# A change to a kernel

A Trainium2 kernel in raw Bass. Each change is traced through the code before it is run; then its result is given, and at the end why.

## The inputs

From the reference program:

~~~python
kernel_name = 'mk_seq_postln_d1_jaxref_r8_66d5f3'
~~~

The reference program's inputs, by name, type and shape:

~~~text
L0_attn_x: float32 [2, 2048, 128]
L0_attn_ln_gamma: float32 [128]
L0_attn_ln_beta: float32 [128]
L0_attn_in_proj_w: float32 [512, 128]
L0_attn_conv_w: float32 [256, 1, 4]
L0_attn_conv_b: float32 [256]
L0_attn_x_proj_w: float32 [96, 256]
L0_attn_dt_proj_w: float32 [256, 64]
L0_attn_dt_proj_b: float32 [256]
L0_attn_A_log: float32 [256, 16]
L0_attn_D: float32 [256]
L0_attn_out_proj_w: float32 [128, 256]
L0_ffn_Wg: float32 [128, 8]
L0_ffn_bg: float32 [8]
L0_ffn_W1: float32 [8, 128, 512]
L0_ffn_b1: float32 [8, 512]
L0_ffn_W2: float32 [8, 512, 128]
L0_ffn_b2: float32 [8, 128]
~~~

## The kernel

This version passes the check below. Parts that the changes do not touch are left out, as marked.

~~~python
from contextlib import ExitStack
import concourse.bass as bass
from concourse import mybir
ALU = mybir.AluOpType
ACT = mybir.ActivationFunctionType
BF16 = mybir.dt.bfloat16
F32 = mybir.dt.float32
U32 = mybir.dt.uint32
AX_X = mybir.AxisListType.X
P = 128
B, L, D = 2, 2048, 128
DI, N, RANK, TAPS = 256, 16, 64, 4
E, H = 8, 512
T = 512
UNITS = B * L // T
TT = T // P
HALVES = DI // P
CH = P // N
ORDER = (0, 2, 1, 3)
QUADS = 8
STEPS = 4 * QUADS
HK = H // P
XP = RANK + 2 * N
NTOK = B * L
MAXT = 2 * NTOK // P + E - 1
ROOM = NTOK // P
REGION = ROOM + 1
ROWS = 2 * NTOK + 2 * E * P
WIDE = 132
K_PARTS = {"base": E, "thresholds": ROOM, "numbers": MAXT, "lane": E, "one8": E, "idc": TT, "spare": 2 * E, "fold": 4 * 32}
K_AT = {}
CONSTS = 0
# ... lines 33 to 35 left out
def fill_order():
    order = [(w, 0) for w in ("T", "u0", "u1", "x", "dt0", "dt1", "c")] + [(w, 1) for w in ("T", "u0", "u1", "z0", "z1")]
    order += [("x", 1), ("dt0", 1), ("dt1", 1), ("T", 2), ("c", 1)] + [(w, 2) for w in ("u0", "u1", "z0", "z1", "x")]
    for j in range(1, UNITS):
        late, early = j + 1 < UNITS, j + 2 < UNITS
        order += [(w, j + 1) for w in ("dt0", "dt1", "c") if late]
        order += [("ranks", j - 2)] if j >= 2 else []
        order += [(w, j + 2) for w in ("T", "u0") if early]
        order += [("out", j - 1)]
        order += [(w, j + 2) for w in ("u1", "z0", "z1") if early]
        order += [("xn", j - 1), ("logits", j - 1)]
        order += [("x", j + 2)] if early else []
    last = UNITS - 1
    return order + [("ranks", last - 1), ("out", last), ("xn", last), ("logits", last), ("ranks", last)]
FILLS = fill_order()
KEPT_BUSY = {3: (4, "dt1", 1), 15: (3, "out", -1), 19: (6, "u1", 2), 23: (3, "z0", 2), 25: (4, "xn", -1), 27: (6, "xn", -1)}
DRAINED_BY_DVE = {(w, u) for w in ("out", "logits", "ranks") for u in range(UNITS)} | {("T", 1), ("u0", 1)}
def fill_of(u, what):
    return FILLS.index((what, u))
def drains_up_to(f):
    by_dve = FILLS[f] in DRAINED_BY_DVE
    return by_dve, sum((w in DRAINED_BY_DVE) == by_dve for w in FILLS[:f + 1])
def mamba_moe(nc, consts, bcsel, du_d, xs, results, x, ln_gamma, ln_beta, in_proj_w, conv_w, conv_b, x_proj_w,
              dt_proj_w, dt_proj_b, A_log, Dskip, out_proj_w, Wg, bg, W1, b1, W2, b2, out):
    with ExitStack() as ctx:
        def sb(name, shape, dt=F32):
            return ctx.enter_context(nc.sbuf_tensor(name, shape, dt))
        def sem(name):
            return ctx.enter_context(nc.semaphore(name))
        def index(entry, engine, most):
            return nc.values_load(entry, engines=(engine,), min_val=0, max_val=most,
                                  skip_runtime_bounds_check_because="the tables are made on the chip within these bounds")
        def after(eng, semaphore, value):
            if value > 0:
                eng.wait_ge(semaphore, value)
        ident = sb("ident", [P, P])
# ... lines 72 to 95 left out
        def const(name):
            return kc[:, K_AT[name][0]:K_AT[name][1]]
# ... lines 98 to 101 left out
        xin = [sb(f"xin{r}", [P, TT, D]) for r in range(4)]
        bst = sb("bst", [P, TT, 6])
        mv = sb("mv", [P, TT, 2])
        minus_half = sb("minus_half", [P, TT])
# ... lines 106 to 130 left out
        wxp_raw = scratch[0:XP, 1536:1792]
        wdt_raw = scratch[:, 1792:1920].rearrange("p (h r) -> p h r", h=HALVES)
        wout_raw = scratch[:, 1920:2176]
        alog_raw = scratch[0:32, 2176:2304]
        alog_nc = scratch[0:32, 2304:2432]
        b1_raw = scratch[0:32, 2432:2560]
        yg = sb("yg", [P, HALVES, T])
        res = sb("res", [P, TT, D])
        cst = sb("cst", [P, TT, 6])
        cmv = sb("cmv", [P, TT, 2])
        cveps = sb("cveps", [P, TT])
        crstd = sb("crstd", [P, TT])
        cnmean = sb("cnmean", [P, TT])
        cnmr = sb("cnmr", [P, TT])
        xn = [sb(f"xn{b}", [P, TT, WIDE]) for b in range(B)]
        xnT = sb("xnT", [P, T])
        lg = sb("lg", [P, TT, E])
        top = sb("top", [P, TT, 8])
        topi = sb("topi", [P, TT, 8], U32)
# ... lines 150 to 200 left out
        bank = [ctx.enter_context(nc.psum_tensor(f"bank{i}", [P, 512], F32)) for i in range(8)]
# ... lines 202 to 227 left out
        s_fd = sem("front_bank_drained_by_act")
# ... lines 229 to 251 left out
        s_bu0 = sem("first_inflow_done_by_tile")
        s_bu = sem("inflow_done")
        s_sc = sem("scan_done")
        s_st = sem("state_kept")
        s_hc = sem("hc_done")
        s_y = sem("y_added")
        s_yd = sem("y_gated")
        s_cst = sem("ln1_stats")
        s_cag = sem("ln1_aggr")
        s_crs = sem("ln1_rstd")
        s_xn = sem("xn_done")
        s_top = sem("top_found")
        s_ti = sem("top_indexed")
        s_exs = sem("ex_shifted")
        s_oh = sem("one_hots")
        s_tk = sem("taken_done")
        s_gex = sem("gate_exp")
        s_es = sem("exp_sum")
        s_er = sem("exp_recip")
# ... lines 271 to 300 left out
        def tile_of(q, j):
            return 16 * (q // 4) + 4 * j + q % 4
        def drained(eng, f):
            by_dve, n = drains_up_to(f)
            eng.wait_ge(s_fv if by_dve else s_fd, n)
        block = ctx.enter_context(nc.Block())
        @block.sync
        def _(sp):
            def load_x(u):
                if u >= 4:
                    drained(sp, fill_of(u - 4, "out"))
                sp.dma_start(xin[u % 4][:], x[u % 2, bass.ds(u // 2 * T, T), :].rearrange("(t p) d -> p t d", p=P))\
                    .then_inc(s_x[u % 4], 16)
# ... lines 314 to 324 left out
            def store_du(u):
                sp.wait_ge(s_du, 2 * u + 2)
                after(sp, s_bu, QUADS * (u - 1) - 1)
                for j in range(4):
                    sp.dma_start(du_d[u % 2].rearrange("h m c (j t) -> j (m c) h t", j=4)[j],
                                 du[32 * j:32 * j + 32, :, :]).then_inc(s_duw[u % 2], 16)
            def store_second_half():
                sp.wait_ge(s_du, 2)
                for j in range(4):
                    sp.dma_start(du_d[0, 1].rearrange("m c (j t) -> j (m c) t", j=4)[j], du[32 * j:32 * j + 32, 1, :])\
                        .then_inc(s_duw[0], 16)
            def store_first_half(j):
                sp.wait_ge(s_du, 1)
                sp.dma_start(du_d[0, 0].rearrange("m c (j t) -> j (m c) t", j=4)[j], du[32 * j:32 * j + 32, 0, :])\
                    .then_inc(s_duw0[j], 16)
            def spread_first_du(j):
                sp.wait_ge(s_duw0[j], 16)
                sp.dma_start(flow[0][:, j, :], du_d[0, 0, 0, :, T * j:T * j + T].unsqueeze(0).broadcast_to([N, CH, T]))\
                    .then_inc(s_dul0[j], 16)
# ... lines 344 to 399 left out
            def load_w1(n):
                e = index(etab[0:1, n:n + 1], mybir.EngineType.SP, E - 1)
                after(sp, e_h, n - 3)
                sp.dma_start(w1r[n % 4], W1.rearrange("e d h -> (e d) h")[bass.ds(e * P, P), :]).then_inc(e_w[n % 4], 16)
            def load_tile(n):
                r = index(rtab[0:1, n:n + 1], mybir.EngineType.SP, E * REGION + E - 1)
                after(sp, e_xT, n - 7)
                after(sp, e_ob, n - 7)
                sp.dma_start(xg[:, n % 8, :], xs[bass.ds(r * P, P), :]).then_inc(e_g[n % 8], 16)
# ... lines 409 to 421 left out
            def load_sum(u):
                for k in range(2):
                    sp.dma_start(ycomb[u][:, k], results[bass.ds(NTOK * k + T * u, T), :]
                                 .rearrange("(p t) d -> p t d", p=P)).then_inc(c_in[u], 16)
            def store(u):
                sp.wait_ge(s_fin, u + 1)
                sp.dma_start(out[u % 2, bass.ds(u // 2 * T, T), :].rearrange("(p t) d -> p t d", p=P),
                             final[u % 4]).then_inc(s_out[u % 4], 16)
# ... lines 430 to 440 left out
        def _(pool):
            chain = [0]
            def link(ins):
                chain[0] += 1
                ins.then_inc(s_k, 1)
                pool.wait_ge(s_k, chain[0])
# ... lines 447 to 449 left out
            link(nc.gpsimd.memset(minus_half[:], -0.5))
            def rsqrt(ve, rs, nm, product, moments, eps, done, u):
                nc.gpsimd.tensor_scalar(ve[:], moments[:, :, 1], eps, None, ALU.add).then_inc(done, 1)
                nc.gpsimd.tensor_scalar(nm[:], moments[:, :, 0], -1.0, None, ALU.mult).then_inc(done, 1)
                pool.wait_ge(done, 4 * u + 2)
                nc.gpsimd.tensor_tensor(rs[:], ve[:], minus_half[:], ALU.pow).then_inc(done, 1)
                pool.wait_ge(done, 4 * u + 3)
                nc.gpsimd.tensor_tensor(product[:], nm[:], rs[:], ALU.mult).then_inc(done, 1)
            def front_rstd(u):
                pool.wait_ge(s_fag, u + 1)
                after(pool, s_xh, u)
                rsqrt(veps, rstd, nmean, nmr, mv, 1e-6, s_frs, u)
            def back_rstd(u):
                pool.wait_ge(s_cag, u + 1)
                after(pool, s_xn, u)
                rsqrt(cveps, crstd, cnmean, cnmr, cmv, 1e-5, s_crs, u)
            def relu_plus_exp(u):
                pool.wait_ge(s_e, u + 2)
                drained(pool, fill_of(u, "dt1"))
                nc.gpsimd.tensor_tensor(relu[:], relu[:], rest[:], ALU.add).then_inc(s_rl, 1)
            def first_relu_plus_exp():
                for h in range(HALVES):
                    pool.wait_ge(s_e, h + 1)
                    drained(pool, fill_of(0, ("dt0", "dt1")[h]))
                    ins = nc.gpsimd.tensor_tensor(relu[:, h, :], relu[:, h, :], rest[:, h, :], ALU.add)
                ins.then_inc(s_rl, 1)
            def times_c(Q, pair):
                u, q = Q // QUADS, Q % QUADS
                pool.wait_ge(s_sc, 4 * Q + 2 * pair + 2)
                after(pool, s_y, Q - 1)
                if q == 0 and pair == 0:
                    drained(pool, fill_of(u, "c"))
                two = slice(pair, 4, 2)
                nc.gpsimd.tensor_tensor(hc[:, Q % 2, two, :], hs[:, Q % 2, two, :],
                                        Crep[u % 3][:].unsqueeze(1).broadcast_to([P, 2, T]), ALU.mult).then_inc(s_hc, 1)
            def less_negative(u):
                pool.wait_ge(s_neg, u)
                nc.gpsimd.tensor_tensor(delta[u % 2][:], relu[:], rest[:], ALU.subtract).then_inc(s_dl, 2)
            def delta_u(u):
                pool.wait_ge(s_dl, 2 * u + 2)
                nc.gpsimd.tensor_tensor(du[:], delta[u % 2][:], uc[u % 3], ALU.mult).then_inc(s_du, 2)
            def shift_ex(u):
                pool.wait_ge(s_top, u + 1)
                nc.gpsimd.tensor_tensor(ex[:], top[:], top[:, :, 0:1].broadcast_to([P, TT, E]), ALU.subtract)\
                    .then_inc(s_exs, 1)
            def mask_ranks(u):
                pool.wait_ge(s_rk, u + 1)
                for k in range(2):
                    ins = nc.gpsimd.tensor_tensor(masked[:, k], oh[:, k], rank[:], ALU.mult)
                ins.then_inc(s_ma, 1)
            def places(u):
                pool.wait_ge(s_pf, u + 1)
                nc.gpsimd.tensor_copy(pos[u % 2][:], posf[:]).then_inc(s_po, 1)
            def tag_rows(u):
                pool.wait_ge(s_xn, u + 1)
                pool.wait_ge(s_er, u + 1)
                pool.wait_ge(s_ti, u + 1)
                row = xn[u % 2]
                nc.gpsimd.tensor_scalar(row[:, :, D], idc, float(T * u), None, ALU.add).then_inc(s_row, 1)
                nc.gpsimd.tensor_copy(row[:, :, D + 1], topi[:, :, 0]).then_inc(s_row, 1)
                nc.gpsimd.tensor_tensor(row[:, :, D + 2], ex[:, :, 0], erec[:], ALU.mult).then_inc(s_row, 1)
                nc.gpsimd.tensor_tensor(second[:], ex[:, :, 1], erec[:], ALU.mult).then_inc(s_row, 1)
                pool.wait_ge(s_row, 5 * u + 4)
                nc.gpsimd.tensor_tensor(row[:, :, D + 3], second[:], row[:, :, D + 2], ALU.subtract).then_inc(s_row, 1)
            def list_rows(u, n):
                if n == 0:
                    pool.wait_ge(s_po, u + 1)
                    pool.wait_ge(s_row, 5 * u + 5)
                    nc.gpsimd.tensor_tensor(carrier[:, u:u + 1], one8[:, 0:1], one8[:, 0:1], ALU.mult)
                nc.gpsimd.indirect_dma_start(
                    out=xs, out_offset=bass.IndirectOffsetOnAxis(ap=pos[u % 2][:, n:n + 1], axis=0),
                    in_=xn[u % 2][:, n % TT, :], in_offset=None).then_inc(s_scat[u % 2], 16)
            def host(j):
                late = j + 1 < UNITS
                for slot in range(2 * QUADS):
# ... lines 525 to 539 left out
                            mask_ranks(j - 2)
                        if slot == 6:
                            places(j - 2)
                            tag_rows(j - 2)
                        if slot in (11, 12, 13, 14):
                            first_row = 2 * (11, 12, 13, 14).index(slot)
                            list_rows(j - 2, first_row)
                            list_rows(j - 2, first_row + 1)
                    if slot == 8 and j >= 1:
                        back_rstd(j - 1)
            front_rstd(0)
            front_rstd(1)
            pool.wait_ge(s_zero, 8)
            for p in range(4):
                rows = sel[32 * p:32 * p + 32, p % 2, :, :].rearrange("r m (n c) -> r m n c", c=CH)
                link(nc.gpsimd.affine_select(out=rows, in_=rows, compare_op=ALU.not_equal, fill=1.0, base=0,
                                             pattern=[[-CH, 4], [0, N], [-1, CH]], channel_multiplier=1))
            link(nc.gpsimd.memset(below[:], 1.0))
            link(nc.gpsimd.affine_select(out=below[:], in_=below[:], compare_op=ALU.is_gt, fill=0.0, base=0,
                                         pattern=[[1, P]], channel_multiplier=-1))
            for b in range(B):
                link(nc.gpsimd.memset(xn[b][:], 0.0))
            link(nc.gpsimd.memset(fills[:], 0.0))
            link(nc.gpsimd.memset(fillb[:], 0.0))
            pool.wait_ge(s_w2, 64)
            nc.gpsimd.tensor_copy(fills[:, :, D], spare[:, 0:E]).then_inc(s_idle, 1)
            nc.gpsimd.tensor_copy(fills[:, :, D + 1], lane).then_inc(s_idle, 1)
            nc.gpsimd.tensor_copy(fillb[:, :, D], spare[:, E:2 * E]).then_inc(s_idle, 1)
            nc.gpsimd.tensor_copy(fillb[:, :, D + 1], lane[:, E - 1:E].broadcast_to([P, E])).then_inc(s_idle, 1)
            first_relu_plus_exp()
            for j in range(UNITS):
                host(j)
            last = UNITS - 1
            shift_ex(last - 1)
# ... lines 574 to 587 left out
            def scatter(n):
                pool.wait_ge(e_id, n + 1)
                pool.wait_ge(e_ob, n + 1)
                nc.gpsimd.tensor_tensor(carrier[:, UNITS + n:UNITS + n + 1], one8[:, 0:1], one8[:, 0:1], ALU.mult)
                nc.gpsimd.indirect_dma_start(
                    out=results, out_offset=bass.IndirectOffsetOnAxis(ap=idn[:, n % 8:n % 8 + 1], axis=0),
                    in_=ybuf[:, n % 8, :], in_offset=None).then_inc(e_sc[n % 8], 16)
            for n in range(MAXT):
                scatter(n)
            for u in range(UNITS):
                pool.wait_ge(s_fe2, 2 * u + 2)
                after(pool, s_fin, u - 3)
                nc.gpsimd.tensor_tensor(frstd[u % 4][:], fveps[u % 4][:], minus_half[:], ALU.pow).then_inc(s_fr2, 1)
                pool.wait_ge(s_fr2, 2 * u + 1)
                nc.gpsimd.tensor_tensor(fnmr[u % 4][:], fnmean[u % 4][:], frstd[u % 4][:], ALU.mult).then_inc(s_fr2, 1)
        @block.tensor
        def _(pe):
            def idle(times):
                for _ in range(times):
                    nc.tensor.matmul(bank[5][:], ones[:], idle_rhs[:])
# ... lines 608 to 628 left out
            def front_bank(u, what):
                f = fill_of(u, what)
                if f >= 2:
                    drained(pe, f - 2)
                return fbank[f % 2]
            def xhat_T(u):
                o = front_bank(u, "T")
                pe.wait_ge(s_xh, u + 1)
                for t in range(TT):
                    ins = nc.tensor.transpose(o[:, P * t:P * t + P], xhat[:, t, :], ident[:])
                ins.then_inc(s_ff, 1)
# ... lines 640 to 650 left out
            def proj_z(u, h):
                o = front_bank(u, ("z0", "z1")[h])
                nc.tensor.matmul(o[:], wzT[:, h, :], hT[u % 2][:, TAPS - 1:]).then_inc(s_ff, 1)
            def late_weights():
                pe.wait_ge(s_w, 64)
                pe.wait_ge(s_al, 1)
                for h in range(HALVES):
                    nc.tensor.transpose(bank[2][:, P * h:P * h + P], wout_raw[:, P * h:P * h + P], ident[:])
                nc.tensor.transpose(bank[3][:, 0:32], alog_nc, ident[0:32, 0:32])
                nc.tensor.transpose(bank[3][:, 32:64], b1_raw, ident[0:32, 0:32]).then_inc(s_pT, 1)
            def first_z(h):
                pe.wait_ge(s_pe, 3)
                nc.tensor.matmul(dbank[h][:], wzT[:, h, :], hT[0][:, TAPS - 1:]).then_inc(s_z0, 1)
            def proj_x(u, hs_):
                o = fbank[fill_of(u, "x") % 2]
                if 0 in hs_:
                    front_bank(u, "x")
                    if u:
                        pe.wait_ge(s_silu, u + 1)
                    else:
                        drained(pe, fill_of(0, "u0"))
                        drained(pe, fill_of(0, "u1"))
                for h in hs_:
                    ins = nc.tensor.matmul(o[0:XP, :], wxpT[:, h, :], uc[u % 3][:, h, :], start=(h == 0), stop=(h == 1))
                if 1 in hs_:
                    ins.then_inc(s_ff, 1)
            def spread_c(u):
                o = front_bank(u, "c")
                drained(pe, fill_of(u, "x"))
                nc.tensor.matmul(o[:], bcs[:, 1, :], xdbl[u % 2][:]).then_inc(s_ff, 1)
            def proj_dt(u, h):
                o = front_bank(u, ("dt0", "dt1")[h])
                drained(pe, fill_of(u, "x"))
                nc.tensor.matmul(o[:], wdtT[:, h, :], xdbl[u % 2][:]).then_inc(s_ff, 1)
            def spread_b(u):
                drained(pe, fill_of(u, "x"))
                after(pe, s_bu, QUADS * u - 1)
                nc.tensor.matmul(Brep[:], bcs[:, 0, :], xdbl[u % 2][:]).then_inc(s_br, 1)
            def spread_pair(R):
                u, r = R // (STEPS // 2), R % (STEPS // 2)
# ... lines 691 to 703 left out
            def add_states(Q):
                u, q = Q // QUADS, Q % QUADS
                pe.wait_ge(s_hc, 2 * Q + 2)
                if q % 4 == 0:
                    after(pe, s_yd, 2 * u + q // 4)
                for j in range(4):
                    ins = nc.tensor.matmul(ybank[32 * j:32 * j + 32, :], fold[:, q % 4, :], hc[:, Q % 2, j, :],
                                           start=(q % 4 == 0), stop=(q % 4 == 3))
                ins.then_inc(s_y, 1)
            def add_skip(u, h):
                nc.tensor.matmul(ybank[:], skip[:, h, :], uc[u % 3][:, h, :], start=False, stop=False)
            def out_proj(u, ts):
                mbank = fbank[fill_of(u, "out") % 2]
                if 0 in ts:
                    front_bank(u, "out")
                    pe.wait_ge(s_yd, 2 * u + 2)
                for t in ts:
                    for h in range(HALVES):
                        ins = nc.tensor.matmul(mbank[:, P * t:P * t + P], yg[:, h, P * t:P * t + P], woutT[:, h, :],
                                               start=(h == 0), stop=(h == 1))
                if TT - 1 in ts:
                    ins.then_inc(s_ff, 1)
            def xn_T(u):
                o = front_bank(u, "xn")
                pe.wait_ge(s_xn, u + 1)
                for t in range(TT):
                    ins = nc.tensor.transpose(o[:, P * t:P * t + P], xn[u % 2][:, t, 0:D], ident[:])
                ins.then_inc(s_ff, 1)
            def logits(u):
                o = front_bank(u, "logits")
                drained(pe, fill_of(u, "xn"))
                for t in range(TT):
                    ins = nc.tensor.matmul(o[:, E * t:E * t + E], xnT[:, P * t:P * t + P], wg_sb[:])
                ins.then_inc(s_ff, 1)
            def keep_busy(newest, times):
                drained(pe, newest - 1)
                for _ in range(times):
                    nc.tensor.matmul(fbank[(newest + 1) % 2][:], ones[:], idle_rhs[:])
            def ranks(u):
                o = front_bank(u, "ranks")
                pe.wait_ge(s_tk, u + 1)
                for t in range(TT + 1):
                    oo = o[:, E * t:E * t + E]
                    for s in range(t):
                        ins = nc.tensor.matmul(oo, ones[:], taken[:, s, :], start=(s == 0), stop=(t == TT and s == TT - 1))
                    if t < TT:
                        nc.tensor.matmul(oo, below[:], taken[:, t, :], start=(t == 0), stop=True)
                ins.then_inc(s_ff, 1)
            def host(j):
                late, early = j + 1 < UNITS, j + 2 < UNITS
                for g in range(STEPS):
# ... lines 755 to 785 left out
                    if g == 16:
                        out_proj(j - 1, (2, 3))
                    if early:
                        if g in (17, 18, 20, 21):
                            conv_u(j + 2, 1, ((17, 18, 20, 21).index(g),))
                        if g == 22:
                            proj_z(j + 2, 0)
                        if g == 24:
                            proj_z(j + 2, 1)
                    if g == 25:
                        xn_T(j - 1)
                    if g == 28:
                        logits(j - 1)
                    if early:
                        if g == 29:
                            proj_x(j + 2, (0,))
                        if g == 30:
                            proj_x(j + 2, (1,))
                    if late and g == 31:
                        spread_b(j + 1)
                    if early and g in KEPT_BUSY:
                        times, what, ahead = KEPT_BUSY[g]
                        keep_busy(fill_of(j + ahead, what), times)
            def first_host(g):
                if g == 2:
                    conv_u(1, 0, (0, 1, 2, 3))
                if g == 3:
                    conv_u(1, 1, (0, 1, 2, 3))
                if g == 4:
                    proj_z(1, 0)
                if g == 5:
                    proj_z(1, 1)
                if g == 8:
                    proj_x(1, (0,))
                if g == 9:
                    proj_x(1, (1,))
                if g == 10:
                    proj_dt(1, 0)
                if g == 12:
                    proj_dt(1, 1)
                if g == 13:
                    xhat_T(2)
                if g == 14:
                    spread_c(1)
                    conv_u(2, 0, (0,))
                if g in (16, 17, 18):
                    conv_u(2, 0, (g - 15,))
                if g in (20, 21, 22, 24):
                    conv_u(2, 1, ((20, 21, 22, 24).index(g),))
                if g == 21:
                    add_skip(0, 0)
                if g == 25:
                    proj_z(2, 0)
                if g == 26:
                    proj_z(2, 1)
                if g == 30:
                    proj_x(2, (0,))
                if g == 31:
                    proj_x(2, (1,))
# ... lines 845 to 870 left out
            def x_T(n):
                pe.wait_ge(e_g[n % 8], 16 * (n // 8 + 1))
                after(pe, e_xe, n - 1)
                nc.tensor.transpose(xT_bank[n % 2][:, 0:P], xg[:, n % 8, 0:D], ident[:]).then_inc(e_xT, 1)
            def hidden(n):
                pe.wait_ge(e_xe, n + 1)
                pe.wait_ge(e_w[n % 4], 16 * (n // 4 + 1))
                after(pe, e_ge, n - 1)
                for k in range(HK):
                    ins = nc.tensor.matmul(h_bank[n % 2][:, P * k:P * k + P], w1r[n % 4][:, P * k:P * k + P],
                                           xTs[:, n % 2, :])
                ins.then_inc(e_h, 1)
            def output(n, e):
                pe.wait_ge(e_ge, n + 1)
                after(pe, e_ob, n - 1)
                for k in range(HK):
                    ins = nc.tensor.matmul(o_bank[n % 2][:, 0:D], hTs[:, n % 2, k, :],
                                           w2_sb[:].rearrange("p e k d -> p (e k d)")[:, bass.ds(e * (HK * D) + k * D, D)],
                                           start=(k == 0), stop=(k == HK - 1))
                ins.then_inc(e_o, 1)
# ... lines 891 to 902 left out
        def _(act):
            def filled(u, what):
                f = fill_of(u, what)
                act.wait_ge(s_ff, f + 1)
                return fbank[f % 2]
            def xhats(u):
                act.wait_ge(s_frs, 4 * u + 4)
                after(act, s_ff, fill_of(u - 1, "T") + 1 if u else 0)
                for t in range(TT):
                    ins = nc.scalar.activation(xhat[:, t, :], xin[u % 4][:, t, :], ACT.Identity, bias=nmr[:, t:t + 1],
                                               scale=rstd[:, t:t + 1])
                ins.then_inc(s_xh, 1)
            def h_evac(u):
                o = filled(u, "T")
                if u >= 2:
                    nc.scalar.copy(hT[u % 2][:, 0:TAPS - 1], hT[u % 2][:, T:]).then_inc(s_carry, 1)
                    act.wait_ge(s_carry, u - 1)
                nc.scalar.activation(hT[u % 2][:, TAPS - 1:], o[:], ACT.Identity, bias=bet[:], scale=gam[:]).then_inc(s_fd, 1)
            def u_evac(u, h):
                o = filled(u, ("u0", "u1")[h])
                if u == 2:
                    drained(act, fill_of(1, "u0"))
                nc.scalar.activation(pre[:, 2 * h, :], o[:], ACT.Identity, bias=cb[:, h:h + 1]).then_inc(s_fd, 1)
            def z_evac(u, h):
                o = filled(u, ("z0", "z1")[h])
                nc.scalar.copy(pre[:, 2 * h + 1, :], o[:]).then_inc(s_fd, 1)
            def first_silus():
                for h in range(HALVES):
                    o = filled(0, ("u0", "u1")[h])
                    nc.scalar.activation(uc[0][:, h, :], o[:], ACT.Silu, bias=cb[:, h:h + 1]).then_inc(s_fd, 1)
                act.wait_ge(s_z0, 1)
                nc.scalar.activation(sz[0][:, 0, :], dbank[0][:], ACT.Silu)
            def last_silu():
                act.wait_ge(s_z0, 2)
                nc.scalar.activation(sz[0][:, 1, :], dbank[1][:], ACT.Silu).then_inc(s_silu, 1)
                act.wait_ge(s_k, 3)
                nc.scalar.activation(scrap[:], minus_half[:], ACT.Exp).then_inc(s_scrap, 1)
            def silus(u):
                drained(act, fill_of(u, "z1"))
                if u == 1:
                    drained(act, fill_of(1, "u0"))
                after(act, s_yd, 2 * (u - 2))
                nc.scalar.activation(gated[u % 3][:], pre[:], ACT.Silu).then_inc(s_silu, 1)
            def xdbl_evac(u):
                o = filled(u, "x")
                after(act, s_br, u - 1)
                nc.scalar.copy(xdbl[u % 2][:], o[0:XP, :]).then_inc(s_fd, 1)
            def c_evac(u):
                o = filled(u, "c")
                after(act, s_hc, 2 * QUADS * (u - 2))
                nc.scalar.copy(Crep[u % 3][:], o[:]).then_inc(s_fd, 1)
            def abs_relu(u, h):
                if h == 0:
                    after(act, s_rl, u)
                    after(act, s_dl, 2 * u)
                o = filled(u, ("dt0", "dt1")[h])
                nc.scalar.activation(rest[:, h, :], o[:], ACT.Abs, bias=dtb[:, h:h + 1]).then_inc(s_abs, 1)
                nc.scalar.activation(relu[:, h, :], o[:], ACT.Relu, bias=dtb[:, h:h + 1]).then_inc(s_fd, 1)
            def exponential(u):
                act.wait_ge(s_abs, 2 * u + 2)
                nc.scalar.activation(rest[:], rest[:], ACT.Exp, scale=-1.0).then_inc(s_e, 1)
            def one_plus(u):
                act.wait_ge(s_e, u + 2)
                if u == 1:
                    for j in range(4):
                        act.wait_ge(s_duw0[j], 16)
                after(act, s_duw[(u - 1) % 2], 64 * ((u - 1) // 2 + 1))
                nc.scalar.activation(minus_w[:], rest[:], ACT.Copy, bias=-1.0, scale=-1.0).then_inc(s_1pe, 1)
            def logarithm(u):
                act.wait_ge(s_1pe, u)
                after(act, s_dr, STEPS // 2 * (u - 1))
                nc.scalar.activation(delta[u % 2][:], minus_w[:], ACT.Ln, scale=-1.0).then_inc(s_ln, 1)
            def negative_part(u):
                act.wait_ge(s_bend, u)
                act.wait_ge(s_rl, u + 1)
                nc.scalar.activation(rest[:], delta[u % 2][:], ACT.Relu, scale=-1.0).then_inc(s_neg, 1)
            def first_softplus():
                for h in range(HALVES):
                    o = filled(0, ("dt0", "dt1")[h])
                    nc.scalar.activation(rest[:, h, :], o[:], ACT.Abs, bias=dtb[:, h:h + 1]).then_inc(s_abs, 1)
                    act.wait_ge(s_abs, h + 1)
                    nc.scalar.activation(rest[:, h, :], rest[:, h, :], ACT.Exp, scale=-1.0).then_inc(s_e, 1)
                    act.wait_ge(s_e, h + 1)
                    nc.scalar.activation(minus_w[:, h, :], rest[:, h, :], ACT.Copy, bias=-1.0, scale=-1.0).then_inc(s_1pe0, 1)
                    nc.scalar.activation(relu[:, h, :], o[:], ACT.Relu, bias=dtb[:, h:h + 1]).then_inc(s_fd, 1)
                xhats(1)
                act.wait_ge(s_pe, 7)
# ... lines 990 to 992 left out
                    nc.scalar.activation(delta[0][:, h, :], minus_w[:, h, :], ACT.Ln, scale=-1.0).then_inc(s_ln0, 1)
            def decay(G):
                u, g = G // STEPS, G % STEPS
                act.wait_ge(s_dr, G // 2 + 1)
                ch = tile_of(g // 4, ORDER[g % 4])
                nc.scalar.activation(dbank[G % 4][:], dbank[G % 4][:], ACT.Exp, scale=negA[:, ch:ch + 1]).then_inc(s_ex, 1)
            def keep(Q):
                act.wait_ge(s_sc, 4 * Q + 4)
                nc.scalar.copy(state[:, Q // QUADS % 2, Q % QUADS, :], hs[:, Q % 2, :, T - 1]).then_inc(s_st, 1)
            def xns(u):
                act.wait_ge(s_crs, 4 * u + 4)
                after(act, s_scat[u % 2], 128 * (u // 2))
                for t in range(TT):
                    ins = nc.scalar.activation(xn[u % 2][:, t, 0:D], res[:, t, :], ACT.Identity, bias=cnmr[:, t:t + 1],
                                               scale=crstd[:, t:t + 1])
                ins.then_inc(s_xn, 1)
            def xnT_evac(u):
                o = filled(u, "xn")
                nc.scalar.copy(xnT[:], o[:]).then_inc(s_fd, 1)
            def gate_exp(u):
                act.wait_ge(s_exs, u + 1)
                nc.scalar.activation(ex[:], ex[:], ACT.Exp).then_inc(s_gex, 1)
            def host(j):
                late, early = j + 1 < UNITS, j + 2 < UNITS
                for g in range(STEPS):
                    decay(STEPS * j + g)
                    if g % 4 == 2 and QUADS * j + g // 4 >= 1:
                        keep(QUADS * j + g // 4 - 1)
                    if g == 10 and j >= 2:
                        gate_exp(j - 2)
                    if g == 22 and j >= 1:
                        xns(j - 1)
                    if g == 25 and j >= 1:
                        xnT_evac(j - 1)
                    if j == 0:
                        first_host(g)
                        continue
                    if late:
                        if g == 2:
                            abs_relu(j + 1, 0)
                        if g == 3:
                            abs_relu(j + 1, 1)
# ... lines 1035 to 1060 left out
            def first_host(g):
                if g == 3:
                    u_evac(1, 1)
                if g == 5:
                    z_evac(1, 0)
                    z_evac(1, 1)
                    silus(1)
                if g == 8:
                    xhats(2)
                if g == 10:
                    xdbl_evac(1)
                if g == 11:
                    abs_relu(1, 0)
                if g == 13:
                    abs_relu(1, 1)
                    exponential(1)
                if g == 14:
                    h_evac(2)
                    one_plus(1)
                if g == 15:
                    c_evac(1)
                if g == 15:
                    logarithm(1)
                if g == 18:
                    negative_part(1)
                if g == 19:
                    u_evac(2, 0)
                if g == 24:
                    u_evac(2, 1)
                if g == 25:
                    z_evac(2, 0)
                if g == 27:
                    z_evac(2, 1)
                    silus(2)
                if g == 31:
                    xdbl_evac(2)
# ... lines 1097 to 1126 left out
            def gelu(n, e):
                act.wait_ge(e_h, n + 1)
                after(act, e_o, n - 1)
                for k in range(HK):
                    ins = nc.scalar.activation(hTs[:, n % 2, k, :], h_bank[n % 2][:, P * k:P * k + P], ACT.Gelu,
                                               bias=b1T[:, bass.ds(e * HK + k, 1)])
                ins.then_inc(e_ge, 1)
# ... lines 1134 to 1144 left out
        def _(dve):
# ... lines 1146 to 1150 left out
            def moments(st, src, mvar, s1, s2, u):
                for t in range(TT):
                    ins = nc.vector.bn_stats(st[:, t, :], src[:, t, :])
                ins.then_inc(s1, 1)
                dve.wait_ge(s1, u + 1)
                for t in range(TT):
                    ins = nc.vector.bn_aggr(mvar[:, t, :], st[:, t, :])
                ins.then_inc(s2, 1)
            def front_stats(u):
                dve.wait_ge(s_x[u % 4], 16 * (u // 4 + 1))
                after(dve, s_frs, 4 * u)
                moments(bst, xin[u % 4], mv, s_fst, s_fag, u)
# ... lines 1163 to 1189 left out
            dve.wait_ge(s_aexp, 1)
            nc.vector.tensor_scalar(negA[:], aexp[:], -1.0, None, ALU.mult).then_inc(s_negA, 1)
            def add_log(u):
                dve.wait_ge(s_ln, u)
                nc.vector.scalar_tensor_tensor(delta[u % 2][:], minus_w[:], 1.0, delta[u % 2][:], ALU.add, ALU.add)\
                    .then_inc(s_bend, 1)
            def first_delta():
                for h in range(HALVES):
                    d = delta[0][:, h, :]
                    dve.wait_ge(s_ln0, h + 1)
                    nc.vector.scalar_tensor_tensor(d, minus_w[:, h, :], 1.0, d, ALU.add, ALU.add).then_inc(s_bend0, 1)
                    dve.wait_ge(s_bend0, h + 1)
                    dve.wait_ge(s_rl, 1)
                    nc.vector.scalar_tensor_tensor(d, d, 0.0, relu[:, h, :], ALU.min, ALU.add).then_inc(s_dl, 1)
                    dve.wait_ge(s_dl, h + 1)
                    nc.vector.tensor_tensor(du[:, h, :], d, uc[0][:, h, :], ALU.mult).then_inc(s_du, 1)
            def second_h():
                f = fill_of(1, "T")
                dve.wait_ge(s_ff, f + 1)
                nc.vector.tensor_scalar(hT[1][:, TAPS - 1:], fbank[f % 2][:], gam[:], bet[:], ALU.mult, ALU.add)\
                    .then_inc(s_fv, 1)
            def second_u():
                f = fill_of(1, "u0")
                dve.wait_ge(s_ff, f + 1)
                nc.vector.tensor_scalar(pre[:, 0, :], fbank[f % 2][:], cb[:, 0:1], None, ALU.add).then_inc(s_fv, 1)
            def inflow(Q):
                u, q = Q // QUADS, Q % QUADS
                if q == 0:
                    dve.wait_ge(s_br, u + 1)
                dve.wait_ge(s_dul[Q % 3], 16 * (Q // 3 + (Q % 3 != 0)))
                nc.vector.tensor_tensor(flow[Q % 3][:], flow[Q % 3][:], Brep[:].unsqueeze(1).broadcast_to([P, 4, T]),
                                        ALU.mult).then_inc(s_bu, 1)
            def first_inflow(j):
                if j == 0:
                    dve.wait_ge(s_br, 1)
                dve.wait_ge(s_dul0[j], 16)
                nc.vector.tensor_tensor(flow[0][:, j, :], flow[0][:, j, :], Brep[:], ALU.mult).then_inc(s_bu0, 1)
                dve.wait_ge(s_bu0, ORDER.index(j) + 1)
            def scan(G):
# ... lines 1229 to 1237 left out
            def post(u, h):
                dve.wait_ge(s_y, QUADS * u + 4 * h + 4)
                if h == 0 and u >= 1:
                    dve.wait_ge(s_ff, fill_of(u - 1, "out") + 1)
                nc.vector.tensor_tensor(yg[:, h, :], ybank[:], sz[u % 3][:, h, :], ALU.mult).then_inc(s_yd, 1)
            def residual(u):
                f = fill_of(u, "out")
                dve.wait_ge(s_ff, f + 1)
                after(dve, s_xn, u)
                nc.vector.scalar_tensor_tensor(res[:].rearrange("p t d -> p (t d)"),
                                               xin[u % 4][:].rearrange("p t d -> p (t d)"), 2.0, fbank[f % 2][:],
                                               ALU.mult, ALU.add).then_inc(s_fv, 1)
            def back_stats(u):
                drained(dve, fill_of(u, "out"))
                after(dve, s_crs, 4 * u)
                moments(cst, res, cmv, s_cst, s_cag, u)
            def best_two(u):
                f = fill_of(u, "logits")
                dve.wait_ge(s_ff, f + 1)
                nc.vector.tensor_tensor(lg[:], fbank[f % 2][:, 0:TT * E].rearrange("p (t e) -> p t e", e=E),
                                        bg_rep[:].unsqueeze(1).broadcast_to([P, TT, E]), ALU.add).then_inc(s_fv, 1)
                drained(dve, f)
                after(dve, s_exs, u)
                for t in range(TT):
                    ins = nc.vector.max(top[:, t, :], lg[:, t, :])
                ins.then_inc(s_top, 1)
                dve.wait_ge(s_top, u + 1)
                after(dve, s_row, 5 * (u - 1) + 2 if u else 0)
                for t in range(TT):
                    ins = nc.vector.max_index(topi[:, t, :], top[:, t, :], lg[:, t, :])
                ins.then_inc(s_ti, 1)
            def one_hots(u):
                dve.wait_ge(s_ti, u + 1)
                after(dve, s_ma, u)
                nc.vector.tensor_tensor(oh[:], lane.unsqueeze(1).unsqueeze(1).broadcast_to([P, 2, TT, E]),
                                        topi[:, :, 0:2].rearrange("p t k -> p k t").unsqueeze(3)
                                        .broadcast_to([P, 2, TT, E]), ALU.is_equal).then_inc(s_oh, 1)
                dve.wait_ge(s_oh, u + 1)
                if u >= 1:
                    dve.wait_ge(s_ff, fill_of(u - 1, "ranks") + 1)
                nc.vector.tensor_tensor(taken[:], oh[:, 0], oh[:, 1], ALU.add).then_inc(s_tk, 1)
            def ranks(u):
                f = fill_of(u, "ranks")
                dve.wait_ge(s_ff, f + 1)
                after(dve, s_ma, u)
                counts = fbank[f % 2][:, 0:(TT + 1) * E].rearrange("p (t e) -> p t e", e=E)
                nc.vector.tensor_tensor(rank[:], counts[:, 0:TT, :], run[:].unsqueeze(1).broadcast_to([P, TT, E]),
                                        ALU.add).then_inc(s_rk, 1)
                dve.wait_ge(s_rk, u + 1)
                nc.vector.tensor_tensor(run[:], run[:], counts[:, TT, :], ALU.add).then_inc(s_fv, 1)
            def place(u):
                dve.wait_ge(s_gex, u + 1)
                nc.vector.reduce_sum(esum[:], ex[:], AX_X).then_inc(s_es, 1)
                dve.wait_ge(s_es, u + 1)
                after(dve, s_row, 5 * u)
                nc.vector.reciprocal(erec[:], esum[:]).then_inc(s_er, 1)
                dve.wait_ge(s_ma, u + 1)
                after(dve, s_po, u)
                nc.vector.reduce_sum(posf[:], masked[:].rearrange("p k t e -> p (k t) e"), AX_X).then_inc(s_pf, 1)
            def host(j):
                late = j + 1 < UNITS
                add_at = 16
                for g in range(STEPS):
# ... lines 1301 to 1309 left out
                        one_hots(j - 2)
                    if g == 6 and j >= 2:
                        ranks(j - 2)
                    if g == 7 and j >= 1:
                        post(j - 1, 1)
                    if g == 11 and j >= 2:
                        place(j - 2)
                    if g == add_at and late:
                        add_log(j + 1)
                    if g == 16 and j >= 1:
                        residual(j - 1)
                    if g == 17 and j >= 1:
                        back_stats(j - 1)
                    if g == 23:
                        post(j, 0)
                    if g == 21 and j + 3 < UNITS:
                        front_stats(j + 3)
                    if g == 29 and j >= 1:
                        best_two(j - 1)
                    if g == 30 and j == UNITS - 1:
                        one_hots(j - 1)
            dve.wait_ge(s_w2, 64)
            nc.vector.tensor_copy(run[:], base).then_inc(s_zero, 1)
            dve.wait_ge(s_zero, 9)
            first_delta()
            second_h()
            for j in range(UNITS):
                host(j)
            last = UNITS - 1
# ... lines 1339 to 1349 left out
            def plan(ins):
                planned[0] += 1
                ins.then_inc(s_plan, 1)
                dve.wait_ge(s_plan, planned[0])
# ... lines 1354 to 1369 left out
            def x_evac(n):
                dve.wait_ge(e_xT, n + 1)
                after(dve, e_h, n - 1)
                nc.vector.tensor_copy(xTs[:, n % 2, :], xT_bank[n % 2][:, 0:P]).then_inc(e_xe, 1)
            def row_facts(n):
# ... lines 1375 to 1382 left out
                nc.vector.scalar_tensor_tensor(prob[:, r], row[:, D + 3:D + 4], is_second[:, r], row[:, D + 2:D + 3],
                                               ALU.mult, ALU.add).then_inc(e_pr, 1)
                after(dve, e_sc[n % 8], 16 * (n // 8))
                nc.vector.scalar_tensor_tensor(idn[:, r], is_second[:, r], float(NTOK), row[:, D:D + 1],
                                               ALU.mult, ALU.add).then_inc(e_id, 1)
            def finish_tile(n, e):
                r = slice(n % 8, n % 8 + 1)
                dve.wait_ge(e_o, n + 1)
                nc.vector.tensor_tensor(ytmp[:, n % 2, :], o_bank[n % 2][:, 0:D], b2_rep[:, bass.ds(e * D, D)],
                                        ALU.add).then_inc(e_ot, 1)
                dve.wait_ge(e_ot, n + 1)
                dve.wait_ge(e_pr, n + 1)
# ... lines 1395 to 1409 left out
            def add_pair(u):
                dve.wait_ge(c_in[u], 32)
                after(dve, s_fin, u - 3)
                nc.vector.tensor_tensor(total[u % 4], ycomb[u][:, 0], ycomb[u][:, 1], ALU.add).then_inc(c_1, 1)
                dve.wait_ge(c_1, u + 1)
                after(dve, s_fa2, u - 1)
                for t in range(TT):
                    ins = nc.vector.bn_stats(fst[u % 2][:, t, :], total[u % 4][:, t, :])
                ins.then_inc(s_fs2, 1)
# ... lines 1419 to 1431 left out
_INS = ["L0_attn_x", "L0_attn_ln_gamma", "L0_attn_ln_beta", "L0_attn_in_proj_w", "L0_attn_conv_w", "L0_attn_conv_b",
        "L0_attn_x_proj_w", "L0_attn_dt_proj_w", "L0_attn_dt_proj_b", "L0_attn_A_log", "L0_attn_D",
        "L0_attn_out_proj_w", "L0_ffn_Wg", "L0_ffn_bg", "L0_ffn_W1", "L0_ffn_b1", "L0_ffn_W2", "L0_ffn_b2"]
def kernel(**inputs):
# ... lines 1436 to 1440 left out
    for name in _INS:
        a = np.ascontiguousarray(inputs[name])
        arrays[name] = a
        args.append(nc.dram_tensor(name, a.shape, mybir.dt.from_np(a.dtype), kind="ExternalInput").ap())
# ... lines 1445 to 1457 left out
    made = [nc.dram_tensor(n, arrays[n].shape, F32, kind="ExternalInput").ap() for n in ("consts", "bcsel")]
    du_d = nc.dram_tensor("du_d", (2, HALVES, 4, CH, 4 * T), F32, kind="Internal").ap()
    xs = nc.dram_tensor("xs", ((E * REGION + E) * P, WIDE), F32, kind="Internal").ap()
    results = nc.dram_tensor("results", (ROWS, D), F32, kind="Internal").ap()
    out = nc.dram_tensor("out", (B, L, D), F32, kind="ExternalOutput").ap()
# ... lines 1463 to 1466 left out
~~~

## The check

Each version is built for the chip and then run in the instruction-level simulator with its race detector on. The run must end, and the outputs must be finite and agree with the reference within bounds. A version can fail by a data race, a semaphore race, a deadlock, NaN or inf, wrong values, a read of memory that it has not written, or a refusal by the build. The simulator fills memory that was never written with NaN and refuses most reads of bytes that still belong to an earlier tile. The race detector takes semaphore waits and drains, with what follows from them, as order. Queue order serves between TensorE's matmuls and transposes, except in the row-tile case below; on another engine it does not order a compute instruction's write after an earlier compute instruction's read, whatever the distance. It also counts as data races, when nothing orders them, two engines on one PSUM bank and 32-partition quadrant, reads included; two matmuls from different row tiles of one tiling mode into one bank and quadrant; and two Pool instructions in which different Q7 cores both read or both write the same 16 partitions, the cores being counted from each operand's start partition. A wait on an engine's compute instruction covers its earlier compute instructions. Most reads of SBUF or PSUM bytes last written under another tensor's name are refused, padding included.

## Change 1, to the kernel above

~~~diff
--- before.py
+++ after.py
@@ -48,8 +48,8 @@
     last = UNITS - 1
     return order + [("ranks", last - 1), ("out", last), ("xn", last), ("logits", last), ("ranks", last)]
 FILLS = fill_order()
-KEPT_BUSY = {3: (4, "dt1", 1), 15: (3, "out", -1), 19: (6, "u1", 2), 23: (3, "z0", 2), 25: (4, "xn", -1), 27: (6, "xn", -1)}
-DRAINED_BY_DVE = {(w, u) for w in ("out", "logits", "ranks") for u in range(UNITS)} | {("T", 1), ("u0", 1)}
+KEPT_BUSY = {3: (4, "dt1", 1), 15: (3, "out", -1), 19: (6, "u1", 2), 23: (3, "z0", 2), 26: (4, "xn", -1), 28: (4, "xn", -1)}
+DRAINED_BY_DVE = {(w, u) for w in ("logits", "ranks") for u in range(UNITS)} | {("out", UNITS - 1)} | {("T", 1), ("u0", 1)}
 def fill_of(u, what):
     return FILLS.index((what, u))
 def drains_up_to(f):
@@ -137,6 +137,10 @@
         yg = sb("yg", [P, HALVES, T])
         res = sb("res", [P, TT, D])
         cst = sb("cst", [P, TT, 6])
+        twice = sb("twice", [P, P])
+        sums = sb("sums", [P, TT])
+        squares = sb("squares", [P, TT])
+        square = sb("square", [P, TT, D])
         cmv = sb("cmv", [P, TT, 2])
         cveps = sb("cveps", [P, TT])
         crstd = sb("crstd", [P, TT])
@@ -258,6 +262,9 @@
         s_yd = sem("y_gated")
         s_cst = sem("ln1_stats")
         s_cag = sem("ln1_aggr")
+        s_tw = sem("two_on_the_diagonal")
+        s_nm = sem("ln1_minus_mean")
+        s_sq = sem("ln1_squares")
         s_crs = sem("ln1_rstd")
         s_xn = sem("xn_done")
         s_top = sem("top_found")
@@ -460,9 +467,21 @@
                 after(pool, s_xh, u)
                 rsqrt(veps, rstd, nmean, nmr, mv, 1e-6, s_frs, u)
             def back_rstd(u):
-                pool.wait_ge(s_cag, u + 1)
+                pool.wait_ge(s_cag, 1)
                 after(pool, s_xn, u)
                 rsqrt(cveps, crstd, cnmean, cnmr, cmv, 1e-5, s_crs, u)
+            def back_mean(u):
+                drained(pool, fill_of(u, "out"))
+                after(pool, s_xn, u)
+                nc.gpsimd.tensor_scalar(cnmean[:], sums[:], -1.0 / D, None, ALU.mult).then_inc(s_nm, 1)
+            def back_spread(u):
+                pool.wait_ge(s_sq, u + 1)
+                pool.wait_ge(s_nm, u + 1)
+                nc.gpsimd.tensor_scalar(cveps[:], squares[:], 1.0 / D, 1e-5, ALU.mult, ALU.add).then_inc(s_crs, 2)
+                pool.wait_ge(s_crs, 4 * u + 2)
+                nc.gpsimd.tensor_tensor(crstd[:], cveps[:], minus_half[:], ALU.pow).then_inc(s_crs, 1)
+                pool.wait_ge(s_crs, 4 * u + 3)
+                nc.gpsimd.tensor_tensor(cnmr[:], cnmean[:], crstd[:], ALU.mult).then_inc(s_crs, 1)
             def relu_plus_exp(u):
                 pool.wait_ge(s_e, u + 2)
                 drained(pool, fill_of(u, "dt1"))
@@ -546,7 +565,9 @@
                             list_rows(j - 2, first_row)
                             list_rows(j - 2, first_row + 1)
                     if slot == 8 and j >= 1:
-                        back_rstd(j - 1)
+                        back_mean(j - 1)
+                    if slot == 10 and j >= 1:
+                        back_spread(j - 1)
             front_rstd(0)
             front_rstd(1)
             pool.wait_ge(s_zero, 8)
@@ -561,6 +582,7 @@
                 link(nc.gpsimd.memset(xn[b][:], 0.0))
             link(nc.gpsimd.memset(fills[:], 0.0))
             link(nc.gpsimd.memset(fillb[:], 0.0))
+            nc.gpsimd.tensor_tensor(twice[:], ident[:], ident[:], ALU.add).then_inc(s_tw, 1)
             pool.wait_ge(s_w2, 64)
             nc.gpsimd.tensor_copy(fills[:, :, D], spare[:, 0:E]).then_inc(s_idle, 1)
             nc.gpsimd.tensor_copy(fills[:, :, D + 1], lane).then_inc(s_idle, 1)
@@ -720,7 +742,10 @@
                 for t in ts:
                     for h in range(HALVES):
                         ins = nc.tensor.matmul(mbank[:, P * t:P * t + P], yg[:, h, P * t:P * t + P], woutT[:, h, :],
-                                               start=(h == 0), stop=(h == 1))
+                                               start=(h == 0), stop=(h == 1 and u == UNITS - 1))
+                    if u < UNITS - 1:
+                        pe.wait_ge(s_tw, 1)
+                        ins = nc.tensor.matmul(mbank[:, P * t:P * t + P], twice[:], xin[u % 4][:, t, :], start=False, stop=True)
                 if TT - 1 in ts:
                     ins.then_inc(s_ff, 1)
             def xn_T(u):
@@ -792,14 +817,13 @@
                             proj_z(j + 2, 0)
                         if g == 24:
                             proj_z(j + 2, 1)
-                    if g == 25:
+                    if g == 26:
                         xn_T(j - 1)
-                    if g == 28:
+                    if g == 29:
                         logits(j - 1)
                     if early:
-                        if g == 29:
+                        if g == 30:
                             proj_x(j + 2, (0,))
-                        if g == 30:
                             proj_x(j + 2, (1,))
                     if late and g == 31:
                         spread_b(j + 1)
@@ -999,6 +1023,24 @@
             def keep(Q):
                 act.wait_ge(s_sc, 4 * Q + 4)
                 nc.scalar.copy(state[:, Q // QUADS % 2, Q % QUADS, :], hs[:, Q % 2, :, T - 1]).then_inc(s_st, 1)
+            def residual(u, ts):
+                if ts[0] == 0:
+                    after(act, s_xn, u)
+                    after(act, s_nm, u)
+                o = filled(u, "out")
+                for t in ts:
+                    ins = nc.scalar.activation(res[:, t, :], o[:, P * t:P * t + P], ACT.Identity, accum_out=sums[:, t:t + 1])
+                if TT - 1 in ts:
+                    ins.then_inc(s_fd, 1)
+            def deviations(u, ts):
+                if ts[0] == 0:
+                    act.wait_ge(s_nm, u + 1)
+                    after(act, s_crs, 4 * u)
+                for t in ts:
+                    ins = nc.scalar.activation(square[:, t, :], res[:, t, :], ACT.Square, bias=cnmean[:, t:t + 1],
+                                               accum_out=squares[:, t:t + 1])
+                if TT - 1 in ts:
+                    ins.then_inc(s_sq, 1)
             def xns(u):
                 act.wait_ge(s_crs, 4 * u + 4)
                 after(act, s_scat[u % 2], 128 * (u // 2))
@@ -1020,9 +1062,13 @@
                         keep(QUADS * j + g // 4 - 1)
                     if g == 10 and j >= 2:
                         gate_exp(j - 2)
-                    if g == 22 and j >= 1:
+                    if g in (17, 18) and j >= 1:
+                        residual(j - 1, ((0, 1), (2, 3))[g - 17])
+                    if g in (19, 20) and j >= 1:
+                        deviations(j - 1, ((0, 1), (2, 3))[g - 19])
+                    if g == 24 and j >= 1:
                         xns(j - 1)
-                    if g == 25 and j >= 1:
+                    if g == 27 and j >= 1:
                         xnT_evac(j - 1)
                     if j == 0:
                         first_host(g)
@@ -1250,7 +1296,7 @@
             def back_stats(u):
                 drained(dve, fill_of(u, "out"))
                 after(dve, s_crs, 4 * u)
-                moments(cst, res, cmv, s_cst, s_cag, u)
+                moments(cst, res, cmv, s_cst, s_cag, 0)
             def best_two(u):
                 f = fill_of(u, "logits")
                 dve.wait_ge(s_ff, f + 1)
@@ -1316,17 +1362,13 @@
                         place(j - 2)
                     if g == add_at and late:
                         add_log(j + 1)
-                    if g == 16 and j >= 1:
-                        residual(j - 1)
-                    if g == 17 and j >= 1:
-                        back_stats(j - 1)
                     if g == 23:
                         post(j, 0)
                     if g == 21 and j + 3 < UNITS:
                         front_stats(j + 3)
-                    if g == 29 and j >= 1:
+                    if g == 30 and j >= 1:
                         best_two(j - 1)
-                    if g == 30 and j == UNITS - 1:
+                    if g == 31 and j == UNITS - 1:
                         one_hots(j - 1)
             dve.wait_ge(s_w2, 64)
             nc.vector.tensor_copy(run[:], base).then_inc(s_zero, 1)
~~~

### Trace

Step 1. The diff, hunk by hunk.
- `KEPT_BUSY`: entries 25 and 27 move to 26 and 28; the latter drops from 6 to 4 matmuls.
- `DRAINED_BY_DVE`: `out` of units 0..6 now counts on `s_fd` (ACT); only `out` of 7 stays on `s_fv`.
- New SBUF: `twice` [128,128], `sums`, `squares` [128,4], `square` [128,4,128]. New semaphores: `s_tw`, `s_nm`, `s_sq`.
- Pool: `back_rstd` waits `s_cag` for 1; new `back_mean` at slot 8 and `back_spread` at slot 10; `twice` is made in the prologue.
- PE: `out_proj` adds `twice` times `xin`; `xn_T` 25 to 26, `logits` 28 to 29, both `proj_x` halves at 30.
- ACT: `residual` at 17/18, `deviations` at 19/20, `xns` 22 to 24, `xnT_evac` 25 to 27.
- DVE: `residual` and `back_stats` leave the host; `moments` gets unit 0; `best_two` 29 to 30, last `one_hots` 30 to 31.

Step 2. `twice` reads `ident`. The lines making `ident` are left out. `act.wait_ge(s_k, 3)` before ACT reads `minus_half` means the `minus_half` memset is the third link, so two linked Pool instructions precede it; that fits `ident` being built there, though those lines are unseen. PE waits `s_tw >= 1` before reading `twice`. The add is Pool SBUF to SBUF on the same partitions, which is legal.

Step 3. The new accumulation. For t=0, h=0 has `start=True`, h=1 has `start=False`, and the third has `start=False, stop=True`. Does a later group's start destroy an earlier one? The Trainium skill's PSUM page says `first_mm` clears bits over the bank, not data. Group t=0 has all three terms before t=1 starts, and PE writes land in issue order. `twice` is symmetric, so the product is 2*xin in [token, D] layout, 128 columns per t, one 2 KiB bank in all. Unit 7 omits the term and DVE's `residual` supplies the 2.0. Values agree.

Step 4. `xin[u % 4]` on PE. The load is waited on by DVE in `front_stats`; the chain `s_fag`, `s_frs`, `s_xh`, then `pe.wait_ge(s_xh, u + 1)` orders PE after it. Overwrite: `load_x(4)` waits `drained` of `out` 0, now `s_fd` from ACT's last residual piece. That follows `s_ff`, hence PE's read. The DVE statistics and ACT `xhats` reads lie earlier in the same chains. `load_x(7)` is covered by `out` 3 alike.

Step 5. Do the `s_fd` counts still name the right drain? Fill order at middle j, after dt0, dt1, c (j+1) and ranks(j-2), is T, u0 (j+2), out(j-1), u1, z0, z1, xn, logits, x. ACT must evacuate u0 before g 17 and u1 after g 18. ACT's middle host is left out. `keep_busy` at PE g 15 waits for u0's drain before `out_proj(j-1, (2, 3))` at g 16, while u1 is finished by PE only at g 21. So u1 cannot be evacuated before the residual. The placement of u0 before g 17 is unseen; PE's need for it at g 15 makes it probable. `xnT_evac` at 27 follows z1, whose PE fill is at g 24, and precedes x, filled at 30. On `s_fv`, DVE now drains ranks(j-2), then logits(j-1), in list order; unit 7 keeps its place.

Step 6. Bank conflicts. `keep_busy` at 19 has newest u1(j+2), waits for `out` drained by ACT, then writes out's bank. z0 takes that bank with f-2 = out, also waited. At 26 and 28 newest is xn; the other bank held z1, waited as drained; logits fills it at 29. While ACT reads `out`, u1 is in the other bank. At j=7, logits(6) has f-2 = out(6), waited.

Step 7. Statistics, u=0. `residual` writes `res` and `sums`; its last piece raises `s_fd`. Pool waits for it and writes `cnmean = -sum/128`, `s_nm`=1. ACT waits `s_nm >= 1`, which also orders its read of `res` after its own writes. Square(res - mean) is summed into `squares`, `s_sq`=1. Pool: `s_crs` becomes 2, waits 2, pow to 3, waits 3, product to 4. `xns` waits 4. `cveps` is squares/128 + 1e-5, the same variance. For u=3: targets 14, 15, 16. Unit 7 by `rsqrt`: starts at 28, waits 30 and 31, ends at 32. `s_cst` and `s_cag` are raised once only, so waits of 1 fit.

Step 8. Overwrites. `res`: `after(act, s_xn, u)` covers `xns` and the earlier deviations. `sums`: `after(act, s_nm, u)`. `square` and `squares`: `after(act, s_crs, 4 * u)`, which follows `s_sq` and Pool's read. `cnmean`: `after(pool, s_xn, u)`. `cnmr`, `crstd` and `cveps` fall under that same wait, since `back_mean` precedes `back_spread`. DVE's unit 7 `residual` waits `s_xn >= 7`. All close.

Step 9. Can the new waits form a cycle? ACT at g 19 waits for Pool slot 8. Reading slot 8 as pair 0 of Q=4, Pool needs `s_sc >= 18`, scans 16 and 17, whose decays ACT issued before g 19. DVE at g 16 waits for `logarithm` through `add_log`; in the first host that is ACT g 15, and the middle host is unseen. ACT at 24 waits for slot 10: scans 20 and 21, with decays issued, and `s_y >= Q - 1`, add_states up to 3, which PE's place is unseen but DVE's `post` at 23 needs too. PE at 26 waits for ACT g 24. If Pool's `less_negative` stood at or before slot 8 and ACT's `negative_part` after g 19, a cycle would exist; the first host's g 18 speaks against it. `load_x(j+3)` now waits for ACT g 18, which needs only scans near 14; DVE g 16 was later in scan order, so SP has already supplied that flow.

Step 10. Removed DVE waits. `post` still waits itself for `s_ff` of out. `best_two` overwrites `lg` after `one_hots` of the previous unit waited `s_ti`. `xnT` is rewritten only after `xn_T(u)`, which follows logits(u-1) on PE. Nothing leaned on the removed block.

Step 11. Space grows by 2,592 bytes per partition; the total cannot be formed from the printed lines.

Step 12. No printed line yields a fault. The riskiest new access is PE's read of `xin`, closed against reload by `drained(sp, fill_of(u - 4, "out"))`. The leftover risk is the unseen ACT and Pool host placement, which would surface as a deadlock or miscount. The forecast is a pass.

Verdict before the run: it passes the check (chance of passing: 84 in 100).

### Result

The version passed the check. It also gave the right result on a Trainium2 chip.

## Why change 1 passed

A near version deadlocked:

~~~text
DeadlockException: Deadlock detected!
simulate(): machine quiescent with 44 timeline(s) still parked — deadlock:
  core 0 I-12039: parked on SemWait { wait: SyncWait { sync_type: semaphore, id: 159, ant_name: Some("decay_done"), wait_mode: sem_ge_imm, wait_value: Some(53), wait_reg: None }, receive_overhead_ns: 11 }
  core 0 I-145: parked on SemWait { wait: SyncWait { sync_type: semaphore, id: 143, ant_name: Some("du_halves_done"), wait_mode: sem_ge_imm, wait_value: Some(6), wait_reg: None }, receive_overhead_ns: 0 }
[cut]
~~~

From that version to this one:

~~~diff
--- before.py
+++ after.py
@@ -264,5 +264,4 @@
         s_cag = sem("ln1_aggr")
         s_tw = sem("two_on_the_diagonal")
-        s_sum = sem("ln1_sums")
         s_nm = sem("ln1_minus_mean")
         s_sq = sem("ln1_squares")
@@ -473,5 +472,5 @@
                 rsqrt(cveps, crstd, cnmean, cnmr, cmv, 1e-5, s_crs, u)
             def back_mean(u):
-                pool.wait_ge(s_sum, u + 1)
+                drained(pool, fill_of(u, "out"))
                 after(pool, s_xn, u)
                 nc.gpsimd.tensor_scalar(cnmean[:], sums[:], -1.0 / D, None, ALU.mult).then_inc(s_nm, 1)
~~~

The place most open to breakage is the new round trip between ACT and Pool. At g 19 ACT runs `act.wait_ge(s_nm, u + 1)`, and only Pool's `back_mean` raises `s_nm`. Here `back_mean` waits `drained(pool, fill_of(u, "out"))`, an `s_fd` count that ACT's last `residual` piece raises at g 18, before ACT needs `s_nm`.

The near version had `pool.wait_ge(s_sum, u + 1)` instead. The diff between the versions removes only the declaration and the wait of `s_sum`, and no increment of it appears, so nothing could raise it. The deciding rule, from the code: every awaited semaphore needs a reachable increment.

The message fits. Pool would stop at slot 8 of host 1 and ACT in `deviations(0, (0, 1))` at g 19. By then `decay` has run for G = 0 to 51, so `decay_done` is 52 and the wait for 53 parks. `du_halves_done` stands at 4 after units 0 and 1; `store_du(2)` waits for 6, which Pool's later `delta_u(2)` would give. The visible message names neither `s_sum` nor Pool, but the two versions differ in nothing but that semaphore and its wait, and the version without them passed.

Such a wait would hang a chip as well (not run). The passing version also gave the right result on the chip.

The trace in hindsight. Step 9 decided it: it followed the ACT to Pool to ACT loop; step 7 named `s_fd` as what releases Pool.

Step 9 has one loose number: ACT g 18 "needs only scans near 14". There `keep` runs with local Q = 3 and `act.wait_ge(s_sc, 4 * Q + 4)` asks for 16 scans of the unit, the last with index 15. Its conclusion stands, since index 15 still comes before DVE's g 16, where the old `residual` stood.

Steps 2, 5 and 9 rested on left-out lines: the making of `ident`, the place of u0's evacuation, and the middle host order on ACT, Pool and PE. The pass settles these for the simulator's schedule: no miscount, cycle or unwritten read arose.

To carry over. When a reduction moves to another engine and gains new handshake semaphores, find for each new wait the instruction that increments that semaphore, and check that the incrementing engine reaches it before it blocks on the reply.
